# A change to a kernel

A Trainium2 kernel in raw Bass. Each change is traced through the code before it is run; then its result is given, and at the end why.

## The inputs

From the reference program:

~~~python
kernel_name = 'mk_hybrid_d1_jaxref_r4_6f4303'
~~~

The reference program's inputs, by name, type and shape:

~~~text
L0_attn_a_x: float32 [2, 2048, 256]
L0_attn_a_Wk: float32 [256, 256]
L0_attn_a_Wv: float32 [256, 256]
L0_attn_a_Wq: float32 [256, 256]
L0_attn_a_Wout: float32 [256, 256]
L0_attn_a_W0: float32 [256, 256]
L0_attn_a_W1: float32 [256, 256]
L0_attn_a_Wg_decay: float32 [1, 256]
L0_attn_a_bg_decay: float32 [1]
L0_attn_a_Wg_lr: float32 [1, 256]
L0_attn_a_bg_lr: float32 [1]
L0_attn_a_Wg_mom: float32 [1, 256]
L0_attn_a_bg_mom: float32 [1]
L0_attn_b_W_dq: float32 [256, 64]
L0_attn_b_W_uq: float32 [64, 256]
L0_attn_b_W_dkv: float32 [256, 64]
L0_attn_b_W_uk: float32 [64, 256]
L0_attn_b_W_uv: float32 [64, 256]
L0_attn_b_W_o: float32 [256, 256]
L0_ffn_gamma: float32 [256]
L0_ffn_beta: float32 [256]
L0_ffn_w_q: float32 [2048, 256]
L0_ffn_keys: float32 [8, 64, 2, 128]
L0_ffn_key_in: float32 [4096, 256]
L0_ffn_key_out: float32 [4096, 256]
~~~

## The kernel

This version passes the check below. Parts that the changes do not touch are left out, as marked.

~~~python
from contextlib import ExitStack
import concourse.bass as bass
from concourse import mybir
F32, F16, BF16 = mybir.dt.float32, mybir.dt.float16, mybir.dt.bfloat16
U16 = mybir.dt.uint16
ALU, ACT, AX = mybir.AluOpType, mybir.ActivationFunctionType, mybir.AxisListType
P = 128
D = 256
DH = D // P
BATCH, SEQ = 2, 2048
T = BATCH * SEQ
BLK = 512
BT = BLK // P
NBLK = T // BLK
# ... lines 15 to 17 left out
ONE = 1
class Chain:
    def __init__(self, eng, sem, base=0):
        self.eng, self.sem, self.base, self.n = eng, sem, base, 0
# ... lines 22 to 35 left out
NY, AHEAD = 3, 3
XT_IN_AT = 13
NH, NK, KD, TOPK = 8, 64, 128, 8
# ... lines 39 to 50 left out
class FeatureNorm:
    LEAD = 5
    def __init__(self, nc, sem, ctx, tag, xt_dram, ident):
        def sb(name, shape, dt=F32):
            return ctx.enter_context(nc.sbuf_tensor(tag + "ln_" + name, shape, dt))
        self.nc, self.xt_dram, self.ident = nc, xt_dram, ident
        self.y = [sb(f"y{i}", [P, BT, D]) for i in range(NY)]
        self.xln, self.xt = ([sb(f"{n}{u}", [P, BT, D]) for u in range(2)] for n in ("xln", "xt"))
        self.xt = [x[:].rearrange("p t d -> p (t d)").rearrange("p (h b) -> p h b", h=DH) for x in self.xt]
        self.stats, self.mv = ([sb(f"{n}{u}", [P, BT, w]) for u in range(2)] for n, w in (("stats", 6), ("mv", 2)))
        self.var_eps, self.rstd = ([sb(f"{n}{u}", [P, BT]) for u in range(2)] for n in ("var_eps", "rstd"))
        self.tmp, self.gate = sb("tmp", [P, BT]), sb("gate", [P, 1])
        self.bn_st = sb("bn_st", [P, DH, NBLK, 6])
        self.pxt = [ctx.enter_context(nc.psum_tensor(f"{tag}ln_pxt{u}", [P, DH, BLK], F32)) for u in range(2)]
        self.y_ready, self.steps = sem(tag + "ln_y_ready"), sem(tag + "ln_steps")
        self.y_stored = [sem(f"{tag}ln_y_stored{i}") for i in range(NY)]
        self.xt_stored = [sem(f"{tag}ln_xt_stored{u}") for u in range(2)]
        self.var_ready, self.root_ready = sem(tag + "ln_var_ready"), sem(tag + "ln_root_ready")
        self.xln_ready, self.xt_ready = sem(tag + "ln_xln_ready"), sem(tag + "ln_xt_ready")
        self.xt_copied, self.counted = sem(tag + "ln_xt_copied"), sem(tag + "ln_counted")
# ... lines 71 to 151 left out
class AttentionAhead:
    WEIGHTS_AT = 2
    def __init__(self, sem, tag, rows, first_w, second_w, W_dq, W_dkv, W_uq, W_uk, W_uv):
        self.rows = rows
        self.up = {"q": first_w[:, 0, :], "k": first_w[:, 1, :], "v": second_w[:, 0, :]}
        self.down = second_w[:, 1, :].rearrange("p (h c) -> p h c", h=DH)
        self.parameters = W_dq, W_dkv, W_uq, W_uk, W_uv
        self.x_loaded, self.var_ready, self.root_ready, self.up_zero, self.weights_loaded = (sem(tag + "en_" + n) for n in (
            "x_loaded", "var_ready", "root_ready", "up_zero", "weights_loaded"))
# ... lines 161 to 168 left out
def product_key_memory(nc, sem, tag, stage, x_dram, y_dram, xt_dram, ident, weights, gamma, beta, ahead=None):
    with ExitStack() as ctx:
        def sb(name, shape, dt=F32):
            return ctx.enter_context(nc.sbuf_tensor(tag + name, shape, dt))
# ... lines 173 to 178 left out
        with ExitStack() as first:
            def fb(name, shape, dt=F32):
                return first.enter_context(nc.sbuf_tensor(tag + name, shape, dt))
# ... lines 182 to 212 left out
        routed_experts(nc, sem, tag, x_dram, y_dram, xt_dram, ident, xt_in, wct, kin_t, kout, scale, shift,
                       xt_loaded, hidden, ahead)
def routed_experts(nc, sem, tag, x_dram, y_dram, xt_dram, ident, xt_in, wct, kin_t, kout, scale, shift, xt_loaded,
                   hidden, ahead):
    with ExitStack() as ctx:
        def sb(name, shape, dt=F32):
            return ctx.enter_context(nc.sbuf_tensor(tag + name, shape, dt))
        def pb(name, shape):
            return ctx.enter_context(nc.psum_tensor(tag + name, shape, F32))
# ... lines 222 to 276 left out
        PAIRS = ((0, 0), (0, 1), (1, 0))
        assert NG == 2 * NS
        def above(eng, s, value):
            if not isinstance(value, int) or value > 0:
                eng.wait_ge(s, ONE + value)
# ... lines 282 to 289 left out
        block = ctx.enter_context(nc.Block())
        @block.gpsimd
        def _(pool):
            nc.gpsimd.iota(rank_iota[:], pattern=[[1, TOPK], [0, TOPK]], base=0, channel_multiplier=0,
                           allow_small_or_imprecise_dtypes=True).then_inc(iota_ready, 1)
            nc.gpsimd.iota(y_iota[:], pattern=[[1, P], [0, PAIR]], base=0, channel_multiplier=0,
                           allow_small_or_imprecise_dtypes=True).then_inc(iota_ready, 1)
            def split_xt(c, slot):
                pool.wait_ge(xt_copied, ONE + c + 1)
                nc.gpsimd.tensor_tensor(xt[slot][:, 1, :, :], xt_in[:], xt[slot][:, 0, :, :], ALU.subtract).then_inc(xt_lo_ready, 1)
            def split_weighted(c, slot, s):
                pool.wait_ge(hi_ready, ONE + c * NS + s + 1)
                if s + 2 < NS or s + 1 < NS and exists(c + 1):
                    pool.wait_ge(hot_ready, ONE + c * NS + s + 3)
                hi, lo = step_parts(slot, s)
                nc.gpsimd.tensor_tensor(lo, weighted[s % WR], hi, ALU.subtract).then_inc(lo_ready, 1)
            def one(c, slot):
                for s in range(NS):
                    split_weighted(c, slot, s)
                    if s == XT_AT and exists(c + 2):
                        split_xt(c + 2, slot)
            split_xt(0, 0)
            split_xt(1, 1)
            if ahead is not None:
                for n in "qkv":
                    nc.gpsimd.memset(ahead.up[n], 0.0).then_inc(ahead.up_zero, 1)
            rounds(pool, one)
# ... lines 317 to 319 left out
        def _(sp):
# ... lines 321 to 341 left out
            for m in range(len(tail_rows)):
                sp.dma_start(en_x[m], y_view[:, m * BT:(m + 1) * BT, :]).then_inc(ahead.x_loaded, 16)
# ... lines 344 to 346 left out
            if ahead is not None:
                sp.wait_ge(ahead.weights_loaded, ONE + 16 * 5)
        @block.tensor
        def _(pe):
# ... lines 351 to 435 left out
        def _(act):
# ... lines 437 to 505 left out
            for m in range(len(tail_rows)):
                act.wait_ge(ahead.var_ready, ONE + m + 1)
                nc.scalar.activation(en_rstd[m], en_var[m], ACT.Sqrt).then_inc(ahead.root_ready, 1)
        @block.vector
        def _(dve):
            PICK_STEPS = 13
            def first_maxima(c, u, sides=(0, 1)):
# ... lines 513 to 515 left out
                for side in sides:
                    for h in range(NH):
                        k0 = (side * NH + h) * NK
# ... lines 519 to 537 left out
            def first_keys(u):
                for side in range(2):
                    for h in range(NH):
                        k0 = (side * NH + h) * NK
# ... lines 542 to 667 left out
            for m in range(len(tail_rows)):
                dve.wait_ge(ahead.x_loaded, ONE + 16 * len(tail_rows))
# ... lines 670 to 676 left out
                nc.vector.tensor_scalar_add(en_var[m], en_mv[m][:, :, 1], LN_EPS).then_inc(ahead.var_ready, 1)
            for m in range(len(tail_rows)):
                dve.wait_ge(ahead.root_ready, ONE + m + 1)
# ... lines 680 to 687 left out
def memory_gradients(nc, sem, read, x_dram, xt_dram, ident, parameters, w, grad0t, feature_stats, experts, gate_w,
# ... lines 689 to 691 left out
    with ExitStack() as ctx:
        def sb(name, shape, dt=F32):
            return ctx.enter_context(nc.sbuf_tensor("mg_" + name, shape, dt))
        def ring(name, shape, n, dt=F32):
            return [sb(f"{name}{i}", shape, dt) for i in range(n)]
        def pb(name):
            return ctx.enter_context(nc.psum_tensor("mg_" + name, [P, DH * P * 2], F32))
# ... lines 699 to 713 left out
        XG, SLOTS = 4, 4
# ... lines 715 to 720 left out
        kin_loaded, kout_loaded = ([sem(f"mg_{n}{i}") for i in range(SLOTS)] for n in ("kin_loaded", "kout_loaded"))
# ... lines 722 to 739 left out
        block = ctx.enter_context(nc.Block())
        def above(eng, what, value):
            if value > 0:
                eng.wait_ge(what, ONE + value)
# ... lines 744 to 759 left out
        def _(sp):
# ... lines 761 to 767 left out
            def load_kin(j):
                above(sp, prep_taken, FIRST_KIN + DH * (j - SLOTS + 1) if j >= SLOTS else 0)
                sp.dma_start(kin[j % SLOTS][:], key_in.rearrange("(x y) d -> y x d", y=P)[:, j * XG:(j + 1) * XG, :]).then_inc(
                    kin_loaded[j % SLOTS], 16)
            def load_kout(j):
                above(sp, kout_lo, j - SLOTS + 1)
                sp.dma_start(kout[j % SLOTS][:], key_out.rearrange("(x y) d -> y x d", y=P)[:, j * XG:(j + 1) * XG, :]).then_inc(
# ... lines 775 to 817 left out
        def _(pool):
            nc.gpsimd.memset(ident[:], 0.0).then_inc(ident_zero, 1)
            pool.wait_ge(ident_zero, ONE + 1)
            nc.gpsimd.affine_select(out=ident[:], in_=ident[:], compare_op=ALU.not_equal, fill=1.0, base=0,
                                    pattern=[[-1, P]], channel_multiplier=1).then_inc(ident_ready, 1)
        @block.tensor
        def _(pe):
# ... lines 825 to 839 left out
            def prepare(n):
# ... lines 841 to 851 left out
                else:
                    i = kin_item(n)
                    j, dh = i // DH, i % DH
                    pe.wait_ge(kin_loaded[j % SLOTS], ONE + (j // SLOTS + 1) * 16)
# ... lines 856 to 945 left out
        def _(act):
# ... lines 947 to 955 left out
            def root(c):
                act.wait_ge(s["var_ready"], ONE + c + 1)
                nc.scalar.activation(rstd[c % 2][:], var_eps[c % 2][:], ACT.Sqrt).then_inc(s["root_ready"], 1)
# ... lines 959 to 967 left out
            def copy_parameters():
                for i, (_, name, bank, sign) in enumerate(turned):
                    act.wait_ge(w_turned, ONE + i + 1)
                    nc.scalar.mul(w[name][:].rearrange("p h d -> p (h d)"), bank[:], sign).then_inc(w_copied, 1)
                act.wait_ge(w_product, ONE + 1)
                nc.scalar.copy(w["W0WkT"][:].rearrange("p h d -> p (h d)"), p_errt[:]).then_inc(w_copied, 1)
            def round_kout(j):
                act.wait_ge(kout_loaded[j % SLOTS], ONE + (j // SLOTS + 1) * 16)
                nc.scalar.mul(kout_home(j, 0), kout[j % SLOTS][:], E_SCALE).then_inc(kout_hi, 1)
# ... lines 977 to 1008 left out
        def _(dve):
# ... lines 1010 to 1107 left out
class ReadInput:
    def __init__(self, nc, sem, row_slots, x_dram, xt_dram):
        self.row_slots = [row_slots[:, 2 * i:2 * i + 2, :] for i in range(AHEAD + 2)]
        self.xt = [r.rearrange("p a d -> p (a d)").rearrange("p (h t) -> p h t", h=DH) for r in self.row_slots[0:AHEAD]]
        self.x = self.row_slots[AHEAD:]
        self.xt_loaded, self.x_loaded = ([sem(f"mr_{n}{i}") for i in range(k)] for n, k in (("xt_loaded", AHEAD), ("x_loaded", 2)))
        self.rows, self.xt_dram = x_dram.rearrange("(n p) d -> p n d", p=P), xt_dram
    def load_xt(self, eng, c):
        eng.dma_start(self.xt[c % AHEAD], self.xt_dram[c, :, :, :]).then_inc(self.xt_loaded[c % AHEAD], 16)
    def load_x(self, eng, c):
        eng.dma_start(self.x[c % 2], self.rows[:, c * 2:c * 2 + 2, :]).then_inc(self.x_loaded[c % 2], 16)
def memory_read(nc, sem, norm, read, y_dram, first_w, second_w):
    with ExitStack() as ctx:
        def pair(name, shape):
            return [ctx.enter_context(nc.sbuf_tensor(f"mr_{name}{u}", shape, F32)) for u in range(2)]
# ... lines 1123 to 1129 left out
        block = ctx.enter_context(nc.Block())
        def above(eng, what, value):
            if value > 0:
                eng.wait_ge(what, ONE + value)
        @block.sync
        def _(sp):
            def load_xt(c):
                above(sp, pre_ready, c - AHEAD + 1)
                read.load_xt(sp, c)
            for c in range(NCH + norm.LEAD - 1):
                if c + AHEAD < NCH:
                    load_xt(c + AHEAD)
                if c < NCH:
                    norm.store_rows(sp, c, out_rows)
                norm.sync_step(sp, c)
            norm.wait_stored(sp)
        @block.tensor
        def _(pe):
            def pre(c):
                u = c % 2
                pe.wait_ge(xt_loaded[c % AHEAD], ONE + (c // AHEAD + 1) * 16)
# ... lines 1151 to 1173 left out
        def _(act):
            def load_x(c):
                above(act, norm.y_ready, c - 1)
                read.load_x(act, c)
            def sigmoid(c):
                act.wait_ge(pre_ready, ONE + c + 1)
                above(act, hid_ready, c - 1)
                nc.scalar.activation(sig[c % 2][:], p_pre[c % 2][:], ACT.Sigmoid).then_inc(sig_ready, 1)
            sigmoid(0)
            for c in range(NCH + norm.LEAD - 1):
                if c + 1 < NCH:
                    sigmoid(c + 1)
                norm.scalar_step(act, c)
                if c + 2 < NCH:
                    load_x(c + 2)
            norm.feature_root(act)
        @block.vector
        def _(dve):
            def hidden(c):
                dve.wait_ge(sig_ready, ONE + c + 1)
                above(dve, out_ready, c - 1)
                nc.vector.tensor_tensor(hid[c % 2][:], p_pre[c % 2][:], sig[c % 2][:], ALU.mult).then_inc(hid_ready, 1)
            def residual(c):
                dve.wait_ge(out_ready, ONE + c + 1)
                dve.wait_ge(x_loaded[c % 2], ONE + (c // 2 + 1) * 16)
                norm.wait_rows_free(dve, c)
                nc.vector.tensor_tensor(norm.rows_of(c), p_out[c % 2][:], x[c % 2], ALU.add).then_inc(norm.y_ready, 1)
            chain = Chain(dve, norm.steps)
            hidden(0)
            for c in range(NCH + norm.LEAD - 1):
                if c + 1 < NCH:
                    hidden(c + 1)
                if c < NCH:
                    residual(c)
                norm.vector_step(dve, chain, c)
            norm.feature_scales(dve)
def neural_memory(nc, sem, read, x_dram, xt_dram, ident, Wk, Wv, Wq, Wout, W0, W1, gate_w, gate_b, experts, first_w, second_w):
    with ExitStack() as ctx:
        def sb(name, shape=(P, DH, D)):
            return ctx.enter_context(nc.sbuf_tensor("nm_" + name, list(shape), F32))
# ... lines 1214 to 1216 left out
        memory_gradients(nc, sem, read, x_dram, xt_dram, ident, {"W0": W0, "Wk": Wk, "Wv": Wv, "W1": W1, "Wout": Wout}, w,
                         grad0t, feature_stats, experts, gate_w, gate_b, Wq, first_w, second_w)
AH, DK, DC = 16, 16, 64
HG = 4
NU = BATCH * AH // HG
GD = HG * DK
QT, QB, STEP = SEQ // P, SEQ // BLK, BLK // P
PAIRS = ((0, 0), (0, 1), (1, 0), (0, 2), (2, 0), (1, 1))
KS_ROWS = len(PAIRS) * DK
M_ROWS = 3
VC = DK + 1
NEG = -1e30
UNIT = sum(STEP * qb + STEP for qb in range(QB))
LOAD_AT, LOAD_EVERY = 2, 2
RING = 3
# ... lines 1232 to 1266 stand in the diff
        def pair(name, shape, dt=F32):
            return [sb(f"{name}{u}", shape, dt) for u in range(2)]
        def pb(name, shape):
            return ctx.enter_context(nc.psum_tensor("ap_" + name, shape, F32))
        XIN, EARLY = 3, len(ahead.rows)
        xln, down, up = ahead.rows, ahead.down, ahead.up
# ... lines 1273 to 1276 left out
        parts = {n: pair("parts_" + n, [P, 3, DH, BLK], BF16) for n in "qk"}
        rest = {n: pair("rest_" + n, [P, DH, CH]) for n in "qk"}
        v = pair("v", [P, AH // HG, BT, HG, VC])
        p_xt, p_v = pb("p_xt", [P, DH, CH]), pb("p_v", [P, DH, CH])
        p_c = [pb(f"p_c{u}", [P, 512]) for u in range(2)]
        p_up = {n: [pb(f"p_{n}{u}", [P, DH, CH]) for u in range(2)] for n in "qk"}
        v_ones = sem("ap_v_ones")
# ... lines 1284 to 1287 left out
        x_loaded, stored = [sem(f"ap_x_loaded{i}") for i in range(XIN)], [sem(f"ap_stored{u}") for u in range(2)]
        per = NBLK // BATCH
        STORES = 16 * 5
        scale = {"q": 0.25, "k": 1.0}
        rows = x_dram.rearrange("(n p) d -> p n d", p=P)
        block = ctx.enter_context(nc.Block())
        def part_of(name, n, part):
            return parts[name][n // 2 % 2][:, part, :, n % 2 * CH:(n % 2 + 1) * CH]
        def above(eng, what, value):
            if value > 0:
                eng.wait_ge(what, ONE + value)
        @block.sync
        def _(sp):
# ... lines 1301 to 1303 left out
            for m in range(EARLY, EARLY + XIN):
                load(m)
            for n in range(NCH):
                m = n // 2
                b, j, u = m // per, m % per, m % 2
                if n % 2 == 0 and n // 2 + XIN + EARLY < NBLK:
                    load(n // 2 + XIN + EARLY)
# ... lines 1311 to 1314 left out
                dst = v_dram[b * groups:(b + 1) * groups, :, j * BT * HG * VC:(j + 1) * BT * HG * VC].rearrange("g p c -> p g c")
                sp.dma_start(dst, v[u][:].rearrange("p g t h c -> p g (t h c)")).then_inc(stored[u], 16)
                for k, name in enumerate("qk"):
                    sp.wait_ge(s["third_" + name], ONE + n + 1)
# ... lines 1319 to 1338 stand in the diff
                above(pe, s["xln_ready"], n // 2 + 1 - EARLY)
                above(pe, s["xt_copied"], n)
                for t in range(2):
                    for h in range(DH):
                        last = nc.tensor.transpose(p_xt[:, h, t * P:(t + 1) * P],
                                                   xln[n // 2 % 2][:, n % 2 * 2 + t, h * P:(h + 1) * P], ident[:])
# ... lines 1345 to 1370 left out
        @block.scalar
        def _(act):
            def root(m):
                act.wait_ge(s["var_ready"], ONE + m + 1 - EARLY)
                nc.scalar.activation(rstd[m % 2][:], var_eps[m % 2][:], ACT.Sqrt).then_inc(s["root_ready"], 1)
            def copy_xt(n):
                act.wait_ge(s["xt_ready"], ONE + n + 1)
                above(act, s["c_ready"], n - 1)
                nc.scalar.copy(xt[n % 2][:], p_xt[:]).then_inc(s["xt_copied"], 1)
            def copy_compressed(n):
# ... lines 1381 to 1390 stand in the diff
                if n + 2 < NCH:
                    copy_xt(n + 2)
                if u == 0:
                    above(act, stored[n // 2 % 2], n // 4 * STORES)
                for name in "qk":
# ... lines 1396 to 1400 left out
                for t in range(2):
                    last = nc.scalar.copy(v[n // 2 % 2][:, :, u * 2 + t, :, 0:DK], p_v[:, t, :].rearrange("p (g h c) -> p g h c", h=HG, c=DK))
                last.then_inc(s["v_copied"], 1)
                for name in "qk":
# ... lines 1405 to 1409 left out
        def _(dve):
            chain = Chain(dve, s["ln_steps"])
            def statistics(m):
                dve.wait_ge(x_loaded[m % XIN], ONE + ((m - EARLY) // XIN + 1) * 16)
# ... lines 1414 to 1422 left out
            def normalise(m):
                dve.wait_ge(s["root_ready"], ONE + m + 1 - EARLY)
# ... lines 1425 to 1427 left out
                    last = nc.vector.tensor_scalar(xln[m % 2][:, t, :], xin[m % XIN][:, t, :], mv[m % 2][:, t, 0:1],
                                                   rstd[m % 2][:, t:t + 1], ALU.subtract, ALU.mult)
                last.then_inc(s["xln_ready"], 1)
# ... lines 1431 to 1437 stand in the diff
                    dve.wait_ge(s["first_" + name], ONE + n + 1)
                    above(dve, s["third_" + name], n - 1)
                    nc.vector.scalar_tensor_tensor(rest[name][u][:], p_up[name][u][:], scale[name], part_of(name, n, 0),
                                                   ALU.mult, ALU.subtract).then_inc(s["rest_" + name], 1)
                if ahead < NBLK:
                    if u == 0:
                        normalise(ahead)
                    else:
                        statistics(ahead)
                for name in "qk":
# ... lines 1448 to 1450 left out
def attention_plan():
    steps = [(n, qb, kt) for n in range(NU) for qb in range(QB) for kt in range(STEP * qb + STEP)]
    weight = [2 * 2 * (BLK - P * max(0, kt - STEP * qb)) + 400 for n, qb, kt in steps]
# ... lines 1454 to 1465 left out
    for k, (_, n, h, qt, kb) in enumerate(pieces):
        last_of[n * QB + qt // STEP] = k
    AHEAD = 2
# ... lines 1469 to 1472 left out
    for g in range(len(steps)):
# ... lines 1474 to 1479 left out
        while k < len(pieces) and done + cost(pieces[k]) / unit_cost / 2 < target:
            fresh.append(pieces[k])
            done += cost(pieces[k]) / unit_cost
            if k in last_of.values():
                closed.append(pieces[k][1] * QB + pieces[k][3] // STEP)
# ... lines 1485 to 1487 left out
    for b, e in enumerate(ends[:-1]):
        turns[e + 2].append(("o", b))
    for g, here in enumerate(turns):
# ... lines 1491 to 1497 stand in the diff
        def sb(name, shape, dt=F32):
# ... lines 1499 to 1525 stand in the diff
        def above(eng, what, value):
            if value > 0:
                eng.wait_ge(what, ONE + value)
        def unit_loaded(eng, n):
# ... lines 1530 to 1542 stand in the diff
                    r, which = i // 2, i % 2
                    tile, part = ((q, k)[which], PAIRS[r][which])
                    src = qk_dram[which, part, n * GD:(n + 1) * GD, :].rearrange("(h d) t -> d h t", d=DK)
                    sp.dma_start(tile[slot][r * DK:(r + 1) * DK, :, :], src).then_inc(loaded[slot], 16)
                else:
                    sp.dma_start(v[slot][:].rearrange("p t h c -> p (t h c)"), v_dram[n, :, :]).then_inc(loaded[slot], 16)
            def rows(b):
                n, qb = b // QB, b % QB
                sp.wait_ge(s["m_ready"], ONE + b + 1)
                for a in range(M_ROWS):
                    for h in range(HG):
                        dst = q[n % SLOTS][KS_ROWS + a:KS_ROWS + a + 1, h, qb * BLK:(qb + 1) * BLK].rearrange("o (x p) -> o x p", p=P)
                        sp.dma_start(dst, m_rows[h * STEP:(h + 1) * STEP, a, :]).then_inc(s["m_loaded"], 16)
            def store(b):
                n, qb = b // QB, b % QB
                sp.wait_ge(s["ao_ready"], ONE + b + 1)
# ... lines 1559 to 1571 stand in the diff
                    due = g % UNIT >= LOAD_AT and (g % UNIT - LOAD_AT) % LOAD_EVERY == 0 and i < N_LOADS
                    if m == 1:
                        due, i = g < N_LOADS, g
                    if due and m < NU:
# ... lines 1576 to 1583 left out
            for i in range(2):
                sp.wait_ge(stored[i], ONE + 16 * len(ends) // 2)
        @block.tensor
        def _(pe):
            number = 0
            def row_scores(n, h, qt, kb):
                nonlocal number
                slot, bank = n % SLOTS, p_ring[number % RING]
# ... lines 1592 to 1598 left out
                last.then_inc(s["turn_ready"], 1)
                number += 1
            def turn_maxima(b):
                nonlocal number
                above(pe, s["turn_taken"], number - (RING - 1))
                pe.wait_ge(s["row_max_ready"], ONE + b + 1)
                nc.tensor.transpose(p_ring[number % RING][:, 0:P], row_max[:], ident[:]).then_inc(s["turn_ready"], 1)
                number += 1
            def turn_output(b):
                nonlocal number
                bank = p_ring[number % RING]
# ... lines 1610 to 1613 left out
                last.then_inc(s["turn_ready"], 1)
                number += 1
            def take_turns(of_step):
                for turn in of_step:
# ... lines 1618 to 1621 left out
                    elif turn[0] == "max":
# ... lines 1623 to 1625 left out
                        if n == 0 and qt % STEP == 0 and (h, kb) == (0, 0):
                            pe.wait_ge(first_loaded[qt // STEP], ONE + 16 * 2 * len(PAIRS))
# ... lines 1628 to 1653 left out
            pe.wait_ge(s["made"], ONE + 3)
            take_turns(prologue)
            pe.wait_ge(s["ones_set"], ONE + SLOTS)
            pe.wait_ge(s["p_o_zero"], ONE + 1)
            for g in range(NST):
                if steps[g][2] == 0:
                    pe.wait_ge(s["m_loaded"], ONE + (starts.index(g) + 1) * 16 * M_ROWS * HG)
# ... lines 1661 to 1665 left out
                if g:
                    weigh_values(g - 1)
                take_turns(turns[g][b:])
            weigh_values(NST - 1)
# ... lines 1670 to 1681 stand in the diff
                for pair in range(2):
                    act.wait_ge(s["s_ready"], ONE + 2 * g + pair + 1)
                    above(act, s["pv_done"], g - 1)
                    nc.scalar.activation(prob[g % 2][:, 2 * pair:2 * pair + 2, off:BLK], p_s[pair][:, :, off:BLK],
                                         ACT.Exp).then_inc(s["prob_ready"], 1)
                if g - 1 in ends:
                    copy_out(ends.index(g - 1))
            copy_out(len(ends) - 1)
        @block.vector
        def _(dve):
            number = 0
            def take_max(piece):
                nonlocal number
                kind, n, h, qt, kb = piece
                qb, row = qt // STEP, h * STEP + qt % STEP
# ... lines 1697 to 1699 left out
                dve.wait_ge(s["turn_ready"], ONE + number + 1)
                nc.vector.reduce_max(part_max[qb][:, row, kb:kb + 1], one[:, 0:cols], axis=AX.X).then_inc(s["turn_taken"], 1)
                number += 1
            def maxima(b):
                qb = b % QB
                dve.wait_ge(s["turn_taken"], ONE + number)
                if b:
                    dve.wait_ge(s["m_ready"], ONE + b)
                nc.vector.reduce_max(row_max[:, 0:ROWS], part_max[qb][:, :, 0:qb + 1], axis=AX.X).then_inc(s["row_max_ready"], 1)
            def split_maxima(b):
                nonlocal number
                bank = p_ring[number % RING][0:ROWS, 0:P]
                dve.wait_ge(s["turn_ready"], ONE + number + 1)
                above(dve, s["m_loaded"], b * 16 * M_ROWS * HG)
                nc.vector.tensor_scalar_mul(m_rows[:, 0, :], bank, -1.0).then_inc(s["m_steps"], 1)
                dve.wait_ge(s["m_steps"], ONE + 2 * b + 1)
                nc.vector.scalar_tensor_tensor(m_rest[:], bank, -1.0, m_rows[:, 0, :], ALU.mult, ALU.subtract).then_inc(s["turn_taken"], 1)
                dve.wait_ge(s["turn_taken"], ONE + number + 1)
                nc.vector.tensor_copy(m_rows[:, 1, :], m_rest[:]).then_inc(s["m_steps"], 1)
                dve.wait_ge(s["m_steps"], ONE + 2 * b + 2)
                nc.vector.tensor_tensor(m_rows[:, 2, :], m_rest[:], m_rows[:, 1, :], ALU.subtract).then_inc(s["m_ready"], 1)
                number += 1
            def normalise(b):
                nonlocal number
                dve.wait_ge(s["turn_ready"], ONE + number + 1)
                bank = p_ring[number % RING][:].rearrange("p (t h c) -> p t h c", t=STEP, h=HG)
# ... lines 1726 to 1732 stand in the diff
                number += 1
            def take_turns(of_step):
                for turn in of_step:
                    if turn[0] == "o":
                        normalise(turn[1])
                    elif turn[0] == "m":
                        split_maxima(turn[1])
                    elif turn[0] == "r":
# ... lines 1741 to 1746 stand in the diff
                nc.vector.memset(part_max[qb][:], NEG).then_inc(s["floor_set"], 1)
            dve.wait_ge(s["row_zero"], ONE + 1)
            dve.wait_ge(s["floor_set"], ONE + QB)
            take_turns(prologue)
# ... lines 1751 to 1753 left out
def attention_output(nc, sem, norm, x_dram, y_dram, ao_dram, W_o):
    with ExitStack() as ctx:
        def pair(name, shape):
            return [ctx.enter_context(nc.sbuf_tensor(f"ao_{name}{u}", shape, F32)) for u in range(2)]
        wo = ctx.enter_context(nc.sbuf_tensor("ao_wo", [P, DH, D], F32))
        rows = [ctx.enter_context(nc.sbuf_tensor(f"ao_rows{i}", [P, 2, D], F32)) for i in range(AHEAD)]
        rows_t, x = pair("rows_t", [P, DH, CH]), pair("x", [P, 2, D])
        p_t = [ctx.enter_context(nc.psum_tensor(f"ao_p_t{u}", [P, DH, CH], F32)) for u in range(2)]
        p_y = [ctx.enter_context(nc.psum_tensor(f"ao_p_y{u}", [P, 2, D], F32)) for u in range(2)]
        wo_loaded, turned, copied, summed = (sem("ao_" + n) for n in ("wo_loaded", "turned", "copied", "summed"))
        rows_loaded, x_loaded = ([sem(f"ao_{n}{u}") for u in range(k)] for n, k in (("rows_loaded", AHEAD), ("x_loaded", 2)))
        ain, xin, yout = (d.rearrange("(n p) d -> p n d", p=P) for d in (ao_dram, x_dram, y_dram))
        block = ctx.enter_context(nc.Block())
        def above(eng, what, value):
            if value > 0:
                eng.wait_ge(what, ONE + value)
        @block.sync
        def _(sp):
            def load_rows(c):
                above(sp, turned, c - AHEAD + 1)
                sp.dma_start(rows[c % AHEAD][:], ain[:, c * 2:c * 2 + 2, :]).then_inc(rows_loaded[c % AHEAD], 16)
            for c in range(AHEAD):
                load_rows(c)
            sp.dma_start(wo[:], W_o.rearrange("(h p) d -> p h d", p=P)).then_inc(wo_loaded, 16)
            for c in range(NCH + norm.LEAD - 1):
                if c + AHEAD < NCH:
                    load_rows(c + AHEAD)
                if c < NCH:
                    norm.store_rows(sp, c, yout)
                norm.sync_step(sp, c)
            norm.wait_stored(sp)
        @block.tensor
        def _(pe):
            def turn(c):
                u = c % 2
                pe.wait_ge(rows_loaded[c % AHEAD], ONE + (c // AHEAD + 1) * 16)
# ... lines 1790 to 1812 left out
        def _(act):
            def load_x(c):
                above(act, norm.y_ready, c - 1)
                act.dma_start(x[c % 2][:], xin[:, c * 2:c * 2 + 2, :]).then_inc(x_loaded[c % 2], 16)
            def copy_rows(c):
                act.wait_ge(turned, ONE + c + 1)
                above(act, summed, c - 1)
                nc.scalar.copy(rows_t[c % 2][:], p_t[c % 2][:]).then_inc(copied, 1)
            load_x(0)
            load_x(1)
            copy_rows(0)
            for c in range(NCH + norm.LEAD - 1):
                if c + 1 < NCH:
                    copy_rows(c + 1)
                norm.scalar_step(act, c)
                if c + 2 < NCH:
                    load_x(c + 2)
            norm.feature_root(act)
        @block.vector
        def _(dve):
            chain = Chain(dve, norm.steps)
            for c in range(NCH + norm.LEAD - 1):
                if c < NCH:
                    dve.wait_ge(summed, ONE + c + 1)
                    dve.wait_ge(x_loaded[c % 2], ONE + (c // 2 + 1) * 16)
                    norm.wait_rows_free(dve, c)
                    nc.vector.tensor_tensor(norm.rows_of(c), p_y[c % 2][:], x[c % 2][:], ALU.add).then_inc(norm.y_ready, 1)
                norm.vector_step(dve, chain, c)
            norm.feature_scales(dve)
LATER_OF_EXPERTS = """
# ... lines 1843 to 1845 left out
""".split()
LATER_OF_TAIL = "en_x_loaded en_var_ready en_root_ready en_up_zero en_weights_loaded".split()
LATER_OF_NORM = """
xt2_loaded gb_loaded bn_steps bn_var_ready bn_root_ready ln_y_ready ln_steps ln_y_stored0 ln_y_stored1
ln_y_stored2 ln_xt_stored0 ln_xt_stored1 ln_var_ready ln_root_ready ln_xln_ready ln_xt_ready ln_xt_copied
ln_counted
""".split()
LATER_OF_READ = """
# ... lines 1854 to 1859 stand in the diff
at_floor_set at_p_o_zero at_row_zero at_loaded0 at_loaded1 at_loaded2 at_v_loaded at_first_loaded0
at_first_loaded1 at_first_loaded2 at_first_loaded3 at_stored0 at_stored1
""".split()
class StageSemaphores:
    def __init__(self, nc, later=()):
        self.nc, self.sems, self.later = nc, [], {}
        for name in later:
            self.later[name] = self.nc.alloc_semaphore(name=name)
            self.sems.append(self.later[name])
            self.nc.gpsimd.sem_inc(self.later[name], ONE)
    def __enter__(self):
        return self.sem
    def sem(self, name):
        if name in self.later:
            return self.later[name]
        self.sems.append(self.nc.alloc_semaphore(name=name))
        self.nc.sync.sem_inc(self.sems[-1], ONE)
        return self.sems[-1]
    def __exit__(self, kind, value, trace):
        if kind is None:
            self.nc.all_engine_barrier()
            self.nc.clear_and_free_semaphores(self.sems)
            self.nc.all_engine_barrier()
def hybrid_block(nc, a, out):
    def scratch(name, shape, dt=F32):
        return nc.dram_tensor(name, shape, dt, kind="Internal").ap()
    x = a["L0_attn_a_x"].rearrange("b s d -> (b s) d")
    y = out.rearrange("b s d -> (b s) d")
    x1, x2, x3 = (scratch(n, (T, D)) for n in ("x1", "x2", "x3"))
    xt0, xt = (scratch(n, (NCH, P, DH, CH)) for n in ("xt0", "xt"))
    qk = scratch("qk", (2, 3, BATCH * D, SEQ), BF16)
    v = scratch("v", (NU, P, QT * HG * VC))
    ao = scratch("attn_rows", (T, D))
# ... lines 1893 to 1897 left out
        return a["L0_ffn_" + name]
    with ExitStack() as ctx:
        first_w, second_w = (ctx.enter_context(nc.sbuf_tensor(n, [P, DH, D], F32)) for n in ("first_w", "second_w"))
# ... lines 1901 to 1907 stand in the diff
            read = ReadInput(nc, f1_sem, row_slots, x, xt0)
            ahead = AttentionAhead(f1_sem, "f1_", normed_rows, first_w, second_w, b("W_dq"), b("W_dkv"), b("W_uq"), b("W_uk"), b("W_uv"))
            with StageSemaphores(nc) as sem:
# ... lines 1911 to 1924 stand in the diff
    import numpy as _np
    import concourse.bacc as _bacc
    from concourse import mybir as _mybir
# ... lines 1928 to 1930 left out
    for name, value in inputs.items():
        a = _np.ascontiguousarray(value)
        arrays[f"in_{name}"] = a
        aps[name] = nc.dram_tensor(f"in_{name}", a.shape, _mybir.dt.from_np(a.dtype), kind="ExternalInput").ap()
    out = nc.dram_tensor("out", (BATCH, SEQ, D), F32, kind="ExternalOutput").ap()
# ... lines 1936 to 1938 left out
~~~

## The check

Each version is built for the chip and then run in the instruction-level simulator with its race detector on. The run must end, and the outputs must be finite and agree with the reference within bounds. A version can fail by a data race, a semaphore race, a deadlock, NaN or inf, wrong values, a read of memory that it has not written, or a refusal by the build. The simulator fills memory that was never written with NaN and refuses most reads of bytes that still belong to an earlier tile.

## Change 1, to the kernel above

~~~diff
--- before.py
+++ after.py
@@ -1232,35 +1232,7 @@
 LEAD, CATCH_UP = 0.58, 1.6
 def piece_columns(qt, kb):
     return min(BLK, (qt + 1) * P - kb * BLK)
-class UnitStart:
-    BLOCKS = 2
-    def __init__(self, nc, sem, ctx, qk_dram):
-        def sb(name, shape, dt=BF16):
-            return ctx.enter_context(nc.sbuf_tensor("at_" + name, shape, dt))
-        self.nc, self.qk_dram = nc, qk_dram
-        self.q0, self.k0 = sb("q0", [P, HG, SEQ]), sb("k0", [P, HG, SEQ])
-        self.identb, self.mask_rows, self.mask_cols = (sb(n, [P, P]) for n in ("identb", "mask_rows", "mask_cols"))
-        self.first_loaded = [sem(f"at_first_loaded{i}") for i in range(QB)]
-        self.mask_zero, self.made = sem("at_mask_zero"), sem("at_made")
-    def load_queries(self, eng, c):
-        for r, (part, _) in enumerate(PAIRS):
-            src = self.qk_dram[0, part, 0:GD, c * BLK:(c + 1) * BLK].rearrange("(h d) t -> d h t", d=DK)
-            eng.dma_start(self.q0[r * DK:(r + 1) * DK, :, c * BLK:(c + 1) * BLK], src).then_inc(self.first_loaded[c], 16)
-    def load_keys(self, eng, c):
-        for i in range(len(PAIRS)):
-            r = (i + len(PAIRS) // 2) % len(PAIRS)
-            src = self.qk_dram[1, PAIRS[r][1], 0:GD, c * BLK:(c + 1) * BLK].rearrange("(h d) t -> d h t", d=DK)
-            eng.dma_start(self.k0[r * DK:(r + 1) * DK, :, c * BLK:(c + 1) * BLK], src).then_inc(self.first_loaded[c], 16)
-    def make_masks(self, pool):
-        nc = self.nc
-        nc.gpsimd.memset(self.mask_rows[:], 0.0).then_inc(self.mask_zero, 1)
-        nc.gpsimd.memset(self.mask_cols[:], 0.0).then_inc(self.mask_zero, 1)
-        pool.wait_ge(self.mask_zero, ONE + 2)
-        nc.gpsimd.affine_select(out=self.mask_rows[:], in_=self.mask_rows[:], compare_op=ALU.is_ge, fill=NEG, base=0,
-                                pattern=[[-1, P]], channel_multiplier=1).then_inc(self.made, 1)
-        nc.gpsimd.affine_select(out=self.mask_cols[:], in_=self.mask_cols[:], compare_op=ALU.is_ge, fill=NEG, base=0,
-                                pattern=[[1, P]], channel_multiplier=-1).then_inc(self.made, 1)
-def attention_project(nc, sem, ahead, unit, x_dram, qk_dram, v_dram, ident):
+def attention_project(nc, sem, ahead, x_dram, qk_dram, v_dram, ident):
     with ExitStack() as ctx:
         def sb(name, shape, dt=F32):
             return ctx.enter_context(nc.sbuf_tensor("ap_" + name, shape, dt))
@@ -1319,20 +1291,8 @@
                     for h in range(DH):
                         dst = qk_dram[k, :, b * D + h * P:b * D + (h + 1) * P, j * BLK:(j + 1) * BLK].rearrange("a r t -> r a t")
                         sp.dma_start(dst, parts[name][u][:, :, h, :]).then_inc(stored[u], 16)
-                if m == per:
-                    for i in range(2):
-                        sp.wait_ge(stored[i], ONE + STORES * per // 2)
-                    unit.load_queries(sp, 0)
-                if m == per + 1:
-                    unit.load_keys(sp, 0)
-                if m == per + 2:
-                    unit.load_queries(sp, 1)
-            unit.load_keys(sp, 1)
             for u in range(2):
                 sp.wait_ge(stored[u], ONE + STORES * NBLK // 2)
-        @block.gpsimd
-        def _(pool):
-            unit.make_masks(pool)
         @block.tensor
         def _(pe):
             def transpose(n):
@@ -1381,10 +1341,10 @@
                 act.wait_ge(s["c_ready"], ONE + n + 1)
                 above(act, s["v_ready"], n - 1)
                 nc.scalar.copy(ct[n % 2][:], p_c[n % 2][:, 0:CH]).then_inc(s["c_copied"], 1)
-            root(EARLY)
             copy_xt(0)
             copy_xt(1)
             copy_compressed(0)
+            root(EARLY)
             act.wait_ge(v_ones, ONE + 2)
             for n in range(NCH):
                 u = n % 2
@@ -1431,7 +1391,6 @@
             for u in range(2):
                 nc.vector.memset(v[u][:, :, :, :, DK:DK + 1].rearrange("p g t h c -> p (g t h) c"), 1.0).then_inc(v_ones, 1)
             statistics(EARLY)
-            nc.vector.tensor_copy(unit.identb[:], ident[:]).then_inc(unit.made, 1)
             for n in range(NCH):
                 u, ahead = n % 2, n // 2 + 2 + n % 2
                 for name in "qk":
@@ -1491,7 +1450,7 @@
         for turn in here:
             assert turn[0] != "m" or g + 3 <= starts[turn[1]], (g, turn)
     return steps, turns, starts, ends, prologue
-def attention_units(nc, sem, unit, row_slots, out_t, qk_dram, v_dram, ao_dram, ident):
+def attention_units(nc, sem, out_t, qk_dram, v_dram, ao_dram, ident):
     steps, turns, starts, ends, prologue = attention_plan()
     NST, SLOTS, ROWS = len(steps), 3, HG * STEP
     with ExitStack() as ctx:
@@ -1499,27 +1458,27 @@
             return ctx.enter_context(nc.sbuf_tensor("at_" + name, shape, dt))
         def pb(name, shape):
             return ctx.enter_context(nc.psum_tensor("at_" + name, shape, F32))
-        identb, mask_rows, mask_cols = unit.identb, unit.mask_rows, unit.mask_cols
-        q = [unit.q0] + [sb(f"q{i}", [P, HG, SEQ], BF16) for i in range(1, SLOTS)]
-        k = [unit.k0] + [sb(f"k{i}", [P, HG, SEQ], BF16) for i in range(1, SLOTS)]
+        identb = sb("identb", [P, P], BF16)
+        mask_rows, mask_cols = sb("mask_rows", [P, P], BF16), sb("mask_cols", [P, P], BF16)
+        q = [sb(f"q{i}", [P, HG, SEQ], BF16) for i in range(SLOTS)]
+        k = [sb(f"k{i}", [P, HG, SEQ], BF16) for i in range(SLOTS)]
         v = [sb(f"v{i}", [P, QT, HG, VC]) for i in range(SLOTS)]
-        prob = [row_slots[:, 0:8, :].rearrange("p a d -> p (a d)").rearrange("p (h t) -> p h t", h=HG), sb("prob1", [P, HG, BLK])]
+        prob = [sb(f"prob{i}", [P, HG, BLK]) for i in range(2)]
         part_max, row_max = [sb(f"part_max{i}", [P, ROWS, QB]) for i in range(QB)], sb("row_max", [P, P])
         m_rows, m_rest = sb("m_rows", [ROWS, M_ROWS, P], BF16), sb("m_rest", [ROWS, P])
         recip = sb("recip", [P, STEP, HG])
-        ao = [row_slots[:, 8 + i, :].rearrange("p (t c) -> p t c", t=STEP) for i in range(2)]
+        ao = [sb(f"ao{i}", [P, STEP, GD]) for i in range(2)]
         gate = sb("gate", [P, 1])
         p_s = [pb(f"p_s{i}", [P, 2, BLK]) for i in range(2)]
         p_o = pb("p_o", [P, BLK])
         p_ring = [pb(f"p_ring{i}", [P, BLK]) for i in range(RING)]
-        names = ("turn_ready", "turn_taken", "row_max_ready", "m_steps", "m_ready",
+        names = ("made", "mask_zero", "turn_ready", "turn_taken", "row_max_ready", "m_steps", "m_ready",
                  "m_loaded", "s_ready", "prob_ready", "pv_done", "out_copied", "ao_steps", "ao_ready", "ones_set", "floor_set", "p_o_zero",
                  "row_zero")
         s = {n: sem("at_" + n) for n in names}
-        s["made"] = unit.made
         loaded = [sem(f"at_loaded{i}") for i in range(SLOTS)]
         v_loaded = sem("at_v_loaded")
-        first_loaded = unit.first_loaded
+        first_loaded = [sem(f"at_first_loaded{i}") for i in range(QB)]
         stored = [sem(f"at_stored{i}") for i in range(2)]
         N_LOADS = 2 * len(PAIRS) + 1
         block = ctx.enter_context(nc.Block())
@@ -1530,13 +1489,26 @@
             eng.wait_ge(loaded[n % SLOTS], ONE + (n // SLOTS + (n % SLOTS != 0)) * 16 * N_LOADS)
         @block.gpsimd
         def _(pool):
+            nc.gpsimd.memset(mask_rows[:], 0.0).then_inc(s["mask_zero"], 1)
+            nc.gpsimd.memset(mask_cols[:], 0.0).then_inc(s["mask_zero"], 1)
+            pool.wait_ge(s["mask_zero"], ONE + 2)
+            nc.gpsimd.affine_select(out=mask_rows[:], in_=mask_rows[:], compare_op=ALU.is_ge, fill=NEG, base=0,
+                                    pattern=[[-1, P]], channel_multiplier=1).then_inc(s["made"], 1)
+            nc.gpsimd.affine_select(out=mask_cols[:], in_=mask_cols[:], compare_op=ALU.is_ge, fill=NEG, base=0,
+                                    pattern=[[1, P]], channel_multiplier=-1).then_inc(s["made"], 1)
             for i in range(SLOTS):
+                if i == 0:
+                    pool.wait_ge(s["made"], ONE + 3)
                 for h in range(HG):
                     for c in range(QB):
                         last = nc.gpsimd.memset(k[i][KS_ROWS:KS_ROWS + M_ROWS, h, c * BLK:(c + 1) * BLK], 1.0)
                 last.then_inc(s["ones_set"], 1)
         @block.sync
         def _(sp):
+            def first_queries(c):
+                for r, (part, _) in enumerate(PAIRS):
+                    src = qk_dram[0, part, 0:GD, c * BLK:(c + 1) * BLK].rearrange("(h d) t -> d h t", d=DK)
+                    sp.dma_start(q[0][r * DK:(r + 1) * DK, :, c * BLK:(c + 1) * BLK], src).then_inc(first_loaded[c], 16)
             def load(n, i):
                 slot = n % SLOTS
                 if i < N_LOADS - 1:
@@ -1559,13 +1531,15 @@
                 g = n % (NU // BATCH)
                 first = n // (NU // BATCH) * SEQ + qb * BLK
                 sp.dma_start(ao_dram[first:first + BLK, g * GD:(g + 1) * GD].rearrange("(t p) c -> p t c", p=P),
-                             ao[b % 2]).then_inc(stored[b % 2], 16)
+                             ao[b % 2][:]).then_inc(stored[b % 2], 16)
+            first_queries(0)
+            first_queries(1)
             for turn in prologue:
                 if turn[0] == "m":
                     rows(turn[1])
             sp.dma_start(v[0][:].rearrange("p t h c -> p (t h c)"), v_dram[0, :, :]).then_inc(v_loaded, 16)
-            for c in range(unit.BLOCKS, QB):
-                unit.load_queries(sp, c)
+            first_queries(2)
+            first_queries(3)
             for g in range(NST):
                 n, i = g // UNIT, (g % UNIT - LOAD_AT) // LOAD_EVERY
                 for m, begin in ((n + 2, n * UNIT), (1, 0)):
@@ -1670,12 +1644,17 @@
             turn_output(len(ends) - 1)
         @block.scalar
         def _(act):
+            def first_keys_of(c):
+                for i in range(len(PAIRS)):
+                    r = (i + len(PAIRS) // 2) % len(PAIRS)
+                    src = qk_dram[1, PAIRS[r][1], 0:GD, c * BLK:(c + 1) * BLK].rearrange("(h d) t -> d h t", d=DK)
+                    act.dma_start(k[0][r * DK:(r + 1) * DK, :, c * BLK:(c + 1) * BLK], src).then_inc(first_loaded[c], 16)
             def copy_out(b):
                 act.wait_ge(s["pv_done"], ONE + ends[b] + 1)
                 above(act, s["ao_ready"], b)
                 nc.scalar.copy(out_t[:], p_o[:]).then_inc(s["out_copied"], 1)
-            for c in range(unit.BLOCKS, QB):
-                unit.load_keys(act, c)
+            for c in range(QB):
+                first_keys_of(c)
             for g in range(NST):
                 n, qb, kt = steps[g]
                 off = P * max(0, kt - STEP * qb)
@@ -1726,7 +1705,7 @@
                 nc.vector.reciprocal(recip[:], bank[:, :, :, DK]).then_inc(s["ao_steps"], 1)
                 above(dve, stored[b % 2], b // 2 * 16)
                 dve.wait_ge(s["ao_steps"], ONE + b + 1)
-                nc.vector.tensor_tensor(ao[b % 2].rearrange("p t (h c) -> p t h c", h=HG), bank[:, :, :, 0:DK],
+                nc.vector.tensor_tensor(ao[b % 2][:].rearrange("p t (h c) -> p t h c", h=HG), bank[:, :, :, 0:DK],
                                         recip[:].unsqueeze(3).to_broadcast([P, STEP, HG, DK]), ALU.mult).then_inc(s["turn_taken"], 1)
                 dve.wait_ge(s["turn_taken"], ONE + number + 1)
                 nc.vector.memset(gate[:], 0.0).then_inc(s["ao_ready"], 1)
@@ -1741,6 +1720,7 @@
                         maxima(turn[1])
                     else:
                         take_max(turn)
+            nc.vector.tensor_copy(identb[:], ident[:]).then_inc(s["made"], 1)
             nc.vector.memset(row_max[:], 0.0).then_inc(s["row_zero"], 1)
             nc.vector.memset(p_o[:], 0.0).then_inc(s["p_o_zero"], 1)
             for qb in range(QB):
@@ -1854,6 +1834,15 @@
 mr_pre_ready mr_sig_ready mr_hid_ready mr_out_ready mr_xt_loaded0 mr_xt_loaded1 mr_xt_loaded2 mr_x_loaded0
 mr_x_loaded1
 """.split()
+LATER_OF_PROJECT = """
+ap_v_ones ap_var_ready ap_root_ready ap_xln_ready ap_xt_ready ap_xt_copied ap_c_ready ap_c_copied ap_q_ready
+ap_k_ready ap_v_ready ap_first_q ap_first_k ap_rest_q ap_rest_k ap_second_q ap_second_k ap_third_q
+ap_third_k ap_v_copied ap_ln_steps ap_x_loaded0 ap_x_loaded1 ap_x_loaded2 ap_stored0 ap_stored1
+""".split()
+LATER_OF_OUTPUT = """
+ao_wo_loaded ao_turned ao_copied ao_summed ao_rows_loaded0 ao_rows_loaded1 ao_rows_loaded2 ao_x_loaded0
+ao_x_loaded1
+""".split()
 LATER_OF_ATTENTION = """
 at_made at_mask_zero at_turn_ready at_turn_taken at_row_max_ready at_m_steps at_m_ready
 at_m_loaded at_s_ready at_prob_ready at_pv_done at_out_copied at_ao_steps at_ao_ready at_ones_set
@@ -1901,7 +1890,8 @@
         ident = ctx.enter_context(nc.sbuf_tensor("ident", [P, P], F32))
         weights = [ctx.enter_context(nc.sbuf_tensor(n, shape, dt)) for n, shape, dt in (
             ("wct_in", [P, DH, NSUB], F32), ("kin_in", [P, 2, DH, NE], F16), ("kout_in", [P, 2, NX, D], F16))]
-        row_slots = ctx.enter_context(nc.sbuf_tensor("row_slots", [P, 2 * (AHEAD + 2), D], F32))
+        shared = ctx.enter_context(ExitStack())
+        row_slots = shared.enter_context(nc.sbuf_tensor("row_slots", [P, 2 * (AHEAD + 2), D], F32))
         normed_rows = [row_slots[:, m * BT:(m + 1) * BT, :] for m in range(2)]
         later = LATER_OF_NORM + LATER_OF_EXPERTS + LATER_OF_TAIL
         with StageSemaphores(nc, ["f1_" + name for name in later] + LATER_OF_READ) as f1_sem:
@@ -1911,14 +1901,15 @@
                 neural_memory(nc, sem, read, x, xt0, ident, m("Wk"), m("Wv"), m("Wq"), m("Wout"), m("W0"), m("W1"),
                               [m("Wg_decay"), m("Wg_lr"), m("Wg_mom")], [m("bg_decay"), m("bg_lr"), m("bg_mom")],
                               (f("w_q"), f("keys"), f("key_in"), f("key_out"), *weights), first_w, second_w)
+            attention_semaphores = StageSemaphores(nc, LATER_OF_PROJECT + LATER_OF_ATTENTION)
             product_key_memory(nc, f1_sem, "f1_", lambda norm: memory_read(nc, f1_sem, norm, read, x1, first_w, second_w),
                                x1, x2, xt, ident, weights, f("gamma"), f("beta"), ahead)
-        with StageSemaphores(nc, LATER_OF_ATTENTION) as sem:
-            with ExitStack() as unit_ctx:
-                unit = UnitStart(nc, sem, unit_ctx, qk)
-                attention_project(nc, sem, ahead, unit, x2, qk, v, ident)
-                attention_units(nc, sem, unit, row_slots, second_w[:].rearrange("p h d -> p (h d)"), qk, v, ao, ident)
-        with StageSemaphores(nc, ["f2_" + name for name in LATER_OF_EXPERTS]) as sem:
+        with attention_semaphores as sem:
+            f2_semaphores = StageSemaphores(nc, ["f2_" + name for name in LATER_OF_NORM + LATER_OF_EXPERTS] + LATER_OF_OUTPUT)
+            attention_project(nc, sem, ahead, x2, qk, v, ident)
+            shared.close()
+            attention_units(nc, sem, second_w[:].rearrange("p h d -> p (h d)"), qk, v, ao, ident)
+        with f2_semaphores as sem:
             product_key_memory(nc, sem, "f2_", lambda norm: attention_output(nc, sem, norm, x2, x3, ao, b("W_o")),
                                x3, y, xt, ident, weights, f("gamma"), f("beta"))
 def kernel(**inputs):
~~~

### Trace

1. The hunks in order:
 - `UnitStart` is removed, with its tensors q0, k0, identb and masks and its semaphores; `attention_project` loses `unit`.
 - Project sync: the early `load_queries`/`load_keys` and the mid-loop `stored` waits go. The gpsimd body goes.
 - Project scalar: `root(EARLY)` moves after `copy_compressed(0)`.
 - Project vector: the identb copy goes.
 - `attention_units` allocates identb, masks, q0, k0, `prob0` and `ao` itself and makes `made`, `mask_zero` and `first_loaded`.
 - Its gpsimd makes the masks and waits on `made`; its sync and scalar load all four query and key blocks; its vector copies identb.
 - Two semaphore lists are new. The attention set is built inside f1, the f2 set inside attention. `row_slots` is closed after the project stage.

2. Does moving `root(EARLY)` close a cycle? EARLY is 2, and the call waits for var_ready at ONE + 1, raised by `statistics(2)` before the vector loop. Ahead of it, scalar now runs `copy_xt(0)`, `copy_xt(1)` and `copy_compressed(0)`. Those wait on xt_ready 1 and 2 and on c_ready 1; the `above` terms are c_ready -1 and 0, and v_ready -1, hence none. TensorE's transposes 0 to 3 use xln from `ahead.rows`, since `n // 2 + 1 - EARLY` is at most 0. Transpose 1 needs xt_copied 1, which scalar gives first. Vector first waits for root_ready in `normalise(2)`, in trip n = 0, behind first_q, which scalar raises after `root(EARLY)`. No printed edge runs from vector back to the three copies, so the order is acyclic. Lines 1345 to 1370 of TensorE are left out.

3. Removed mid-loop waits: `sp.wait_ge(stored[i], ONE + STORES * per // 2)` only guarded the early loads. The last waits, `stored[u]` at ONE + STORES * NBLK // 2 (80 * 4 = 320), remain, so every qk and v store has landed before sync leaves the project block. The Trainium skill's DMA page says the full completion count means that the data has landed.

4. The new first reads of qk_dram come from sync (`first_queries`) and scalar (`first_keys_of`) in the next block. Sync itself made the wait. Does scalar have an order? Scalar's old `load_keys` for blocks 2 and 3 stood at the same place, with no wait of its own there, reading stores that sync had waited for. The ordering rests on the end of the block, and the same boundary protects all reuse of project memory in the units stage. Blocks 0 and 1 now read at the same point, written by the same waited stores.

5. Counts on `first_loaded[c]`: six query DMAs plus six key DMAs at 16 give 192. TensorE waits ONE + 16 * 2 * 6 = ONE + 192, the whole of it, so no partial mixture from two queues can satisfy the wait. Rows: r runs 0 to 5, each 16 partitions, so 0 to 95. The ones memset covers k rows 96 to 98 and `rows` writes q rows 96 to 98; these are disjoint from the loads.

6. Can the prologue deadlock? Sync issues queries 0 and 1, then `rows` of the prologue (waits m_ready), then v, then queries 2 and 3. Before, queries 0 and 1 were loaded earlier and 2 and 3 came after v. Any prologue turn needing block 2 before `rows` would have hung already. Scalar issues keys 0 to 3 with no waits. TensorE's first wait is made at ONE + 3.

7. `made`: two affine_selects on gpsimd and one copy on vector give 3. Vector's copy is its first instruction and reads `ident`, complete since the first stage. Gpsimd waits ONE + 3 before the ones memsets, after issuing both of its own selects, and vector needs nothing from gpsimd to copy. All three increments are needed, so one meaning only. The selects follow `pool.wait_ge(s["mask_zero"], ONE + 2)`, as the skill's GPSIMD page wants a semaphore between dependent Pool instructions. SBUF bf16 operands suit gpsimd.

8. SBUF in units. `row_slots` is 10 * 256 * 4 = 10240 bytes per partition. The new `prob0` is 4 * 512 * 4 = 8192 and the two `ao` 2 * 1024 = 2048, together 10240. Everything else merely changes owner: q, k, identb and masks were already live in this stage. So the stage total is unchanged, each size a multiple of 32. The project stage holds less than before (no 32 KiB of q0 and k0), and f2 holds 10 KiB less.

9. Is the close of `shared` safe? `row_slots` is the last tensor entered in the outer context; f1's tensors are gone and the project's own stack has exited. Its last readers are the project's transposes and its last writers `normalise`, upstream of the stores that sync waits for. `ahead.rows` and `read` are not used afterwards; units takes `out_t` from `second_w`. The outer exit closes an already empty stack.

10. Semaphores. LATER_OF_PROJECT has 9 + 9 + 8 = 26 names and LATER_OF_ATTENTION 7 + 8 + 8 + 5 = 28, so 54 live beside f1's. f1's printed lists are 18 + 5 + 9, plus the experts list left out. f2 takes 18 + 9 plus the experts list beside the 54. Against the 256 on the core, of which some are reserved, that leaves room even with some dozens unseen.

11. Could a base increment race? `self.nc.gpsimd.sem_inc(self.later[name], ONE)` for attention is issued before f1's last work, and f1's `__exit__` has a barrier before and after its clear. The f2 increments precede the attention exit's barriers likewise. Each exit clears only its own `self.sems`. Would f1's clear strike attention's? The list is explicit, and f1's later numbers may lie on both sides of attention's; the call takes the list, and the printed code passes no range. Names match: `"ap_"`, `"at_"`, `"f2_"` with norm names, and `"ao_"` for output. A name missed by a list would fall to `nc.sync.sem_inc`, still valid because waits are ONE + value.

12. Operand forms: `ao[b % 2][:]` replaces an AP in both the multiply and the store, with shape [P, 4, 64]. `prob[g % 2]` was already a plain tensor for slot 1, so both indexings work. First writes precede reads: Exp fills prob before the weighing and the multiply fills ao before the store, each behind prob_ready and ao_ready.

13. The changed places all close. The riskiest new access is scalar's read of qk_dram blocks 0 and 1, closed by `sp.wait_ge(stored[u], ONE + STORES * NBLK // 2)` and the block end; next comes reuse of `row_slots`, whose bytes match exactly. The forecast is a pass, with the unseen clearing of non-adjacent semaphores as the small remaining doubt.

Verdict before the run: it passes the check (chance of passing: 90 in 100).

### Result

The version passed the check. It also gave the right result on a Trainium2 chip.

## Why change 1 passed

A near version failed with a semaphore race:

~~~text
SemaphoreRace: PE (I-20205) increments semaphore 134:ap_c_ready from 2 to 3 and is not ordered after Activation (I-20501)'s wait for it >= 2, which can be met by SP (I-20086) (incremented it to 1) and also by this update: on hardware the wait may pass after either.
~~~

From that version to this one:

~~~diff
--- before.py
+++ after.py
@@ -1835,4 +1835,13 @@
 mr_x_loaded1
 """.split()
+LATER_OF_PROJECT = """
+ap_v_ones ap_var_ready ap_root_ready ap_xln_ready ap_xt_ready ap_xt_copied ap_c_ready ap_c_copied ap_q_ready
+ap_k_ready ap_v_ready ap_first_q ap_first_k ap_rest_q ap_rest_k ap_second_q ap_second_k ap_third_q
+ap_third_k ap_v_copied ap_ln_steps ap_x_loaded0 ap_x_loaded1 ap_x_loaded2 ap_stored0 ap_stored1
+""".split()
+LATER_OF_OUTPUT = """
+ao_wo_loaded ao_turned ao_copied ao_summed ao_rows_loaded0 ao_rows_loaded1 ao_rows_loaded2 ao_x_loaded0
+ao_x_loaded1
+""".split()
 LATER_OF_ATTENTION = """
 at_made at_mask_zero at_turn_ready at_turn_taken at_row_max_ready at_m_steps at_m_ready
@@ -1893,11 +1902,13 @@
                               [m("Wg_decay"), m("Wg_lr"), m("Wg_mom")], [m("bg_decay"), m("bg_lr"), m("bg_mom")],
                               (f("w_q"), f("keys"), f("key_in"), f("key_out"), *weights), first_w, second_w)
+            attention_semaphores = StageSemaphores(nc, LATER_OF_PROJECT + LATER_OF_ATTENTION)
             product_key_memory(nc, f1_sem, "f1_", lambda norm: memory_read(nc, f1_sem, norm, read, x1, first_w, second_w),
                                x1, x2, xt, ident, weights, f("gamma"), f("beta"), ahead)
-        with StageSemaphores(nc, LATER_OF_ATTENTION) as sem:
+        with attention_semaphores as sem:
+            f2_semaphores = StageSemaphores(nc, ["f2_" + name for name in LATER_OF_NORM + LATER_OF_EXPERTS] + LATER_OF_OUTPUT)
             attention_project(nc, sem, ahead, x2, qk, v, ident)
             shared.close()
             attention_units(nc, sem, second_w[:].rearrange("p h d -> p (h d)"), qk, v, ao, ident)
-        with StageSemaphores(nc, ["f2_" + name for name in LATER_OF_EXPERTS]) as sem:
+        with f2_semaphores as sem:
             product_key_memory(nc, sem, "f2_", lambda norm: attention_output(nc, sem, norm, x2, x3, ao, b("W_o")),
                                x3, y, xt, ident, weights, f("gamma"), f("beta"))
~~~

The fragile place is the base increment of the project semaphores, once `root(EARLY)` stands behind the copies. `sem` for an unlisted name runs `self.nc.sync.sem_inc(self.sems[-1], ONE)` inside the stage, with no printed barrier before the engines wait.

`copy_compressed(0)` waits for `ap_c_ready` at `ONE + n + 1`, which is 2. In the near version the wait can be met by SP's base plus the first TensorE increment. If SP's base is late, it can also be met by two TensorE increments. The message names that pair: SP (I-20086) and PE (I-20205), against Activation's (I-20501) wait.

In the kernel before the change `root(EARLY)` came first. Likely it protected the wait: var_ready follows `statistics(EARLY)`, which waits for `x_loaded` from SP's DMAs, issued after SP's base increments.

The passing version lists the names in `LATER_OF_PROJECT` and builds `attention_semaphores` before `product_key_memory`. The base then comes from `self.nc.gpsimd.sem_inc`, and `self.nc.all_engine_barrier()` in f1's `__exit__` stands between it and every wait. `f2_semaphores` does the same across the attention exit. The rule, that an increment which a wait does not count but which can also meet it must be ordered after the wait or after the increments that it counts, comes from the message and the check.

The trace in hindsight. The forecast was right. Step 11 decided it, with base increments placed ahead of f1's and the attention stage's exit barriers.

Its remark "still valid because waits are ONE + value" is false: an unlisted `ap_c_ready` takes its base from SP inside the stage, and the near version raced on exactly that.

Step 2 tested the moved `root(EARLY)` only for a cycle, not for the ordering it had given. Its claim that scalar raises first_q rests on left-out lines. Step 6 leans on the earlier code for the prologue, and step 4 on the end of a block. Step 7 states the GPSIMD page too widely: the page asks for the wait where a Pool instruction reads partitions that a different core wrote in the Pool instruction before it.

The recounts hold: 320, 192, 10240 bytes, 26 + 28 = 54 names. The result settles the doubts about clearing non-adjacent semaphores, about space and about the prologue's order.

To carry over. When a change moves an engine's first wait in a stage whose semaphores get a base increment from another engine, check what still orders that base before each wait, or before the increments that the wait does not count: a barrier after the increment, or a chain of waits from the incrementing engine.
